# A change to a kernel

A Trainium2 kernel in raw Bass. Each change is traced through the code before it is run; then its result is given, and at the end why.

## The inputs

From the reference program:

~~~python
kernel_name = 'mk_gps_d1_gnn_r8_240d61'
~~~

The reference program's inputs, by name, type and shape:

~~~text
x: float32 [12500, 256]
src: int32 [212500]
dst: int32 [212500]
edge_weight: float32 [212500]
L0_gnn_W_l: float32 [256, 256]
L0_gnn_b_l: float32 [256]
L0_gnn_W_r: float32 [256, 256]
L0_mix_wq: float32 [256, 256]
L0_mix_bq: float32 [256]
L0_mix_wk: float32 [256, 256]
L0_mix_bk: float32 [256]
L0_mix_wv: float32 [256, 256]
L0_mix_bv: float32 [256]
L0_mix_wo: float32 [256, 256]
L0_mix_bo: float32 [256]
L0_ffn_Wr: float32 [256, 8]
L0_ffn_br: float32 [8]
L0_ffn_W1: float32 [8, 256, 512]
L0_ffn_b1: float32 [8, 512]
L0_ffn_W2: float32 [8, 512, 256]
L0_ffn_b2: float32 [8, 256]
L0_ffn_gamma: float32 [256]
L0_ffn_beta: float32 [256]
~~~

## The kernel

This version passes the check below. Parts that the changes do not touch are left out, as marked.

~~~python
import math
from contextlib import ExitStack
import concourse.bass as bass
from concourse import mybir
F32 = mybir.dt.float32
F16 = mybir.dt.float16
F32R = mybir.dt.float32r
I32 = mybir.dt.int32
ALU = mybir.AluOpType
ACT = mybir.ActivationFunctionType
AX = mybir.AxisListType
P = 128
EPS = 1e-5
def wait(eng, sem, value):
    if not (isinstance(value, int) and value <= 0):
        eng.wait_ge(sem, value)
def build_layer(nc, x, src, dst, W_l, b_l, W_r, wq, bq, wk, bk, wv, bv, wo, bo,
                Wr, br, W1, b1, W2, b2, gamma, beta, out):
    N, D = x.shape
    E = src.shape[0]
    NE, _, F = W1.shape
    C = D // P
# ... lines 23 to 25 left out
    QT = 4
    QR = QT * P
    NQ = N // QR
    TAIL = N - NQ * QR
    TAILS = [min(P, TAIL - P * s) for s in range(math.ceil(TAIL / P))]
    BN = 2 * P
    NB = math.ceil(N / BN)
# ... lines 33 to 36 left out
    TCOLS = NB * TB
    BATCH = [(0, 4), (4, 8), (8, 13), (13, 17), (17, 21), (21, 25), (25, 30), (30, 34)]
    NBT = len(BATCH)
    SLOTS = TB // 2
# ... lines 41 to 46 stand in the diff
    KEY_QUADS = [3 - b % 2 for b in range(DELAY)]
    KEYS_OF = [list(range(sum(KEY_QUADS[:b]), sum(KEY_QUADS[:b + 1]))) for b in range(DELAY)]
    assert sum(KEY_QUADS) == NQ + 1
    PARTS = 2
    XS = 2048.0
    RING = 12992
# ... lines 53 to 55 left out
    RUNS = [(k, k + LO.count(LO[k])) for k in range(TB) if k == 0 or LO[k] != LO[k - 1]]
# ... lines 57 to 59 left out
    assert all(len(set(LO[k0:k1])) == 1 for k0, k1 in BATCH)
    CAP = float(math.ceil(N * 1.25 / NE))
    GW = D + 4
    GT = math.ceil(N / P)
    assert TAIL > 0 and len(TAILS) == 2 and NQ % 2 == 0 and NB % 2 == 1 and BN * (NB - 1) == NQ * QR
# ... lines 65 to 68 left out
    with ExitStack() as ctx:
        def sb(name, shape, dtype=F32):
            return ctx.enter_context(nc.sbuf_tensor(name, shape, dtype))
        def sem(name):
            return ctx.enter_context(nc.semaphore(name))
        YT = NB * C * BN - (BN - TAIL)
        yT = sb("yT", [P, YT])
        with nc.sbuf_tensor("mats", [P, 6 * C * D], F32) as mats, nc.sbuf_tensor("edges", [P, 2 * TCOLS], F32) as edges, \
                nc.sbuf_tensor("ring", [P, RING], F32) as ring:
            pass
        W1_lo_t = sb("W1_lo_t", [P, 2 * C * F], F32R)
        sb("rest_of_mats", [P, 6 * C * D - 2 * C * F])
        W2_lo_t = sb("W2_lo_t", [P, NF * D], F32R)
        sb("rest_of_edges", [P, 2 * TCOLS - NF * D])
        HS = 4
        PART_WORDS = 2 * C * F + NF * D + 4 * C * QR + 2 * HS * QR
        parts = sb("parts", [P, PART_WORDS], F32R)
        sb("rest_of_ring", [P, RING - PART_WORDS])
        ohh = sb("ohh", [P, SLOTS * WIN], F16)
        work = sb("work", [P, 9 * 512])
        blo_b, gamma_b, beta_b = sb("blo_b", [P, 2 * D]), sb("gamma_b", [P, D]), sb("beta_b", [P, D])
        M_s, KS_s = sb("M_s", [P, C, D]), sb("KS_s", [P, C, P])
        Wr_s = sb("Wr_s", [P, C, NE])
        bq_c, bq1_c = sb("bq_c", [P, C]), sb("bq1_c", [P, C])
        br_r = sb("br_r", [1, NE])
        ident, ones = sb("ident", [P, P]), sb("ones", [P, P])
        minus_h = sb("minus_h", [P, P], F16)
        iota_f = sb("iota_f", [P, WIN + STRIP])
        rstd_a, nmr_a = sb("rstd_a", [P, (NQ + 1) * QT]), sb("nmr_a", [P, (NQ + 1) * QT])
        ysum = sb("ysum", [P, C, NB])
        flag = sb("flag", [1, 1], I32)
        cntp = sb("cntp", [P, 1])
        idxb = sb("idxb", [P, 2 * TB], I32)
        mv, bst = sb("mv", [P, 2 * QT, 2]), sb("bst", [P, 2 * QT, 6])
        rstd2, nmr2 = sb("rstd2", [P, QT]), sb("nmr2", [P, QT])
        cnts = sb("cnts", [P, 2])
        idx = edges[:, 0:TCOLS].bitcast(I32)
# ... lines 106 to 111 left out
        msgs = ring[:, 0:MSGS].bitcast(F16).rearrange("p (k r) -> p k r", r=SLOT)
        strips = ring[:, MSGS:MSGS + KEPT * SW].rearrange("p (n d) -> p n d", d=SW)
        assert MSGS + KEPT * SW <= RING
        oh = ohh[:, :].rearrange("p (k w) -> p k w", w=WIN)
        at = {"yT": DELAY * C * BN, "ring": 0}
        def early(n, whole="yT"):
# ... lines 118 to 124 stand in the diff
        kb1 = [early(2 * D) for _ in range(2)]
        ek = [early(2 * D) for _ in range(2)]
        phi = early(QT * D).rearrange("p (s d) -> p s d", d=D)
        kx_s = early(C * KXW).rearrange("p (c d) -> p c d", c=C)
        kxT = early(C * D).rearrange("p (c d) -> p c d", c=C)
        ks_r = early(D)[0:1, :]
        kvT = early(C * P).rearrange("p (c d) -> p c d", c=C)
        inside = [early(TCOLS) for _ in range(2)]
        raw = inside[0][:, 0:NCH * P].bitcast(I32).rearrange("p (c e) -> p c e", e=P)
        rawf = inside[1][:, 0:NCH * P].rearrange("p (c e) -> p c e", e=P)
        offs = early(TCOLS, "ring").bitcast(I32)
        b1k_b = early(D)
        bv_r = early(D)[0:1, :]
        mask = early(P)
        warm = early(1)
        iota_i = early(WIN, "ring").bitcast(I32)
        zeros = early(GW, "ring")
        wraw = [early(C * D).rearrange("p (c d) -> p c d", c=C) for _ in range(2)]
        g_parts = early(PARTS * D // 2, "ring").bitcast(F16)
        g_row = early(GW, "ring")
        g_src = early(1, "ring").bitcast(I32)
        g_dst = early(1, "ring")
        g_dsts = early(P, "ring")
        g_same = early(P, "ring")
        g_before = early(P, "ring")
        g_later = early(P, "ring")
        g_dup, g_pad, g_dup2, g_gap, g_dump = (early(1, "ring") for _ in range(5))
        g_dump_i, g_to = early(1, "ring").bitcast(I32), early(1, "ring").bitcast(I32)
        g_sum = early(GW, "ring")
        g_back = early(GW, "ring")
        g_cnt = early(1, "ring")
        g_mean = early(D, "ring")
        g_out = early(PARTS * D // 2, "ring").bitcast(F16)
        g_node_i, g_node = early(NB, "ring").bitcast(I32), early(NB, "ring")
        g_p, g_ra, g_rb = (early(1, "ring") for _ in range(3))
        assert at["yT"] <= YT and at["ring"] <= RING
        xr0, xn2, xT2, pq, qb, aggS, rl, x1, yr = (work[:, n * 512:(n + 1) * 512] for n in range(9))
        XR1 = MSGS + KEPT * SW
        xr = [xr0, ring[:, XR1:XR1 + 2 * D]]
        assert XR1 + 2 * D <= RING
        late_at = [0, PART_WORDS]
        def late(n, dtype=F32):
            k = 0 if dtype == F32R else 1
            late_at[k] += n
            return (parts, ring)[k][:, late_at[k] - n:late_at[k]]
# ... lines 170 to 176 left out
        y_hi, y_lo = ([late(C * QR, F32R).rearrange("p (c t) -> p c t", c=C) for _ in range(2)] for _ in range(2))
        h_hi, h_lo = ([late(QR, F32R) for _ in range(HS)] for _ in range(2))
        h_full = [late(QR), M_s[:, :, :].rearrange("p c d -> p (c d)")]
        rt = late(16 * NE)[0:1, :].rearrange("a (r n) -> a r n", n=NE)
        ysr, mean_c, gate_b = (late(C) for _ in range(3))
        gates, pick = late(2)[0:1, :], late(2)[0:1, :].bitcast(I32)
        b1_c = late(2 * FC).rearrange("p (e f) -> p e f", e=2)
        assert late_at[0] == PART_WORDS and late_at[1] <= RING
        z = [t.rearrange("p (s d) -> p s d", d=D)
             for t in (mats[:, 2 * C * F:2 * C * F + QT * D], edges[:, NF * D:NF * D + QT * D])]
# ... lines 187 to 189 left out
        y_in = [work[:, u * QT * D:(u + 1) * QT * D].rearrange("p (s d) -> p s d", d=D) for u in range(2)]
        x1_in = [work[:, (2 + u) * QT * D:(3 + u) * QT * D].rearrange("p (s d) -> p s d", d=D) for u in range(2)]
        pa = ctx.enter_context(nc.psum_tensor("pa", [P, 2, 512], F32))
        pc = ctx.enter_context(nc.psum_tensor("pc", [P, 2, 512], F32))
# ... lines 194 to 200 stand in the diff
            xr_loaded0 xr_loaded1 xn2_ready xt2_turned xt2_ready q_made eq_made phq_made nrm_made nrm_eps nrm_rec qhat_made
            cnt_max cnt_rec based o_made rl_made x1_made d_rstd d_stats
            y_made yt_turned yt_ready x1_stored y_stored
            route_step route_exp logits_made ysum_made mean_made picked gates_made gates_spread gates_taken
# ... lines 205 to 213 left out
        def quad_io(eng, table, tile, q, signal, store):
            if isinstance(q, int) and q == NQ:
                pairs = [(tile[0:n, t, :], table[q * QR + t * P:q * QR + t * P + n, :]) for t, n in enumerate(TAILS)]
            else:
                pairs = [(tile[:, :, :], quad_rows(table, q))]
            for a, b in pairs:
                (eng.dma_start(b, a) if store else eng.dma_start(a, b)).then_inc(signal, 16)
        def quad_dmas(q, u):
            if isinstance(q, int) and q == NQ:
                return 16 * (NQ // 2 + len(TAILS))
            return (q - u) * 8 + 16
        def block_io(eng, table, tile, d, signal, store):
            t3 = tile.rearrange("p (s d) -> p s d", d=D)
            if isinstance(d, int) and d == NB - 1:
                pairs = [(t3[0:n, t, :], table[d * BN + t * P:d * BN + t * P + n, :]) for t, n in enumerate(TAILS)]
            else:
                pairs = [(t3, table[bass.ds(d * BN, BN), :].rearrange("(s p) d -> p s d", p=P))]
            for a, b in pairs:
# ... lines 232 to 239 stand in the diff
            return TABLE[n] if n <= NQ else n - NQ - 1
        def stores_before(n):
            return 16 * (n // XB) + (16 if n % XB == 0 and n > 0 else 0)
        def table_stored(eng):
            for m in range(XB):
                eng.wait_ge(s[f"xn_stored{m}"], stores_before(m + XB * len(range(m, NQ + 1, XB))))
# ... lines 246 to 277 left out
            if isinstance(b, int) and b == NB - 1:
                return 16 * ((k1 - k0) * b + len(batch_tiles(b, q)))
            return 16 * (k1 - k0) * (b + 1)
        def is_int(v, n):
# ... lines 282 to 293 stand in the diff
        ROUTE_EXP = (3, 7, 21)
        W_LOADS, B_LOADS = 16 * 6, 16 * 7
        NG = math.ceil(NCH / 4)
        def hbank(f):
            return (pa if f % 4 < 2 else pc)[:, f % 2, :]
        def y_quad(part, q):
            at = q * 2 * C * BN
            if is_int(q, NQ):
                return [(part[:, c, 0:TAIL], yT[:, at + c * BN:at + c * BN + TAIL]) for c in range(C)]
            return [(part.rearrange("p c (b t) -> p b c t", b=2),
                     yT[:, bass.ds(at, 2 * C * BN)].rearrange("p (b c t) -> p b c t", b=2, c=C))]
# ... lines 305 to 319 left out
        while reached < BN:
            k = LO.index(max(lo for lo in LO if lo <= reached))
            COVER.append((k, reached, min(LO[k] + WIN, BN) - reached))
            assert 0 < COVER[-1][2] <= P and (reached >= TAIL or k < LAST)
# ... lines 324 to 326 left out
        def general_pool(pool):
# ... lines 328 to 335 left out
            with pool.Fori(0, ET) as t:
                pool.wait_ge(s["g_src_set"], t + 1)
                pool.sem_inc(s["waits_taken"], 1)
# ... lines 339 to 343 left out
                pool.sem_inc(s["waits_taken"], 1)
                pool.indirect_dma_start(out=sum_rows[:, :], out_offset=bass.IndirectOffsetOnAxis(ap=g_to, axis=0),
                                        in_=g_sum, in_offset=None, compute_op=ALU.add).then_inc(s["g_added"], 16)
# ... lines 347 to 358 left out
            pool.sem_inc(s["g_done"], 1)
# ... lines 360 to 366 left out
        def general_dve(dve):
# ... lines 368 to 374 left out
            with dve.Fori(0, ET) as t:
                V.tensor_tensor(g_dst, rel[:, bass.ds(t, 1)], offs[:, bass.ds(t, 1)], ALU.add)
# ... lines 377 to 383 left out
                V.tensor_tensor(g_row[:, 0:D], g_parts[:, 0:D], g_parts[:, D:2 * D], ALU.add)\
                    .then_inc(s["g_row_made"], 1)
                V.tensor_tensor(g_before, g_same, g_later, ALU.mult)
# ... lines 387 to 393 left out
                V.scalar_tensor_tensor(out=g_to, in0=g_gap, scalar=g_dup2, in1=g_dst, op0=ALU.mult, op1=ALU.add)\
# ... lines 395 to 398 left out
            with dve.Fori(0, GT) as t:
# ... lines 400 to 404 left out
                V.tensor_scalar(g_mean, g_back[:, 0:D], g_cnt, None, ALU.mult).then_inc(s["g_mean_step"], 1)
# ... lines 406 to 418 left out
            V.tensor_scalar(g_p, g_dump, float(GT * P), None, ALU.subtract)
            V.tensor_copy(g_node, g_node_i).then_inc(s["g_index"], 1)
            dve.wait_ge(s["g_index"], 1)
            for i, (k, node, n) in enumerate(COVER):
                V.tensor_scalar(idx3[:, :, k], g_node, float(node), N - 1.0, ALU.add, ALU.min)
                V.tensor_scalar(g_ra, g_p, float(n), None, ALU.is_lt)
                V.tensor_scalar(g_rb, g_p, node - LO[k] + 1.0, None, ALU.add).then_inc(s["g_index"], 1)
                dve.wait_ge(s["g_index"], 4 * i + 2)
                V.tensor_tensor(g_rb, g_rb, g_ra, ALU.mult).then_inc(s["g_index"], 1)
                dve.wait_ge(s["g_index"], 4 * i + 3)
                V.tensor_scalar(g_rb, g_rb, -1.0, None, ALU.add).then_inc(s["g_index"], 1)
# ... lines 430 to 436 left out
        def _(sp):
            def edge_list(lst):
                full, rest = (NCH - 1) * P, ET - (NCH - 1) * P
                sp.dma_start(raw[:, 0:NCH - 1, :], lst[0:full * P].rearrange("(c p e) -> p c e", p=P, e=P))\
                    .then_inc(s["raw_loaded"], 16)
                sp.dma_start(raw[0:rest - 1, NCH - 1, :], lst[full * P:(ET - 1) * P].rearrange("(p e) -> p e", e=P))\
                    .then_inc(s["raw_loaded"], 16)
# ... lines 444 to 454 stand in the diff
            for t, v in ((blo_b[:, 0:D], b_l), (blo_b[:, D:2 * D], bo), (gamma_b, gamma), (beta_b, beta)):
                sp.dma_start(t[:, :], v.partition_broadcast(P)).then_inc(s["biases_loaded"], 16)
            for t, v in ((bv_r, bv), (br_r, br)):
                sp.dma_start(t[:, :], v.rearrange("(a n) -> a n", a=1)).then_inc(s["biases_loaded"], 16)
            sp.dma_start(bq_c[:, :], bq.rearrange("(c p) -> p c", p=P), allow_slow_non_contiguous=True)\
                .then_inc(s["biases_loaded"], 16)
# ... lines 461 to 467 stand in the diff
                    sp.wait_ge(s["raw_padded"], 2)
                    edge_list(src)
            store_parts(NQ)
            if_general(sp, general_sp)
# ... lines 472 to 474 left out
            for kq in range(NQ + 1 - XB):
                sp.wait_ge(s["xn_ready"], NQ + kq + 2)
                load_x(NQ + 1 + XB + kq)
# ... lines 478 to 490 left out
            for n, e in enumerate(chosen):
# ... lines 492 to 499 left out
            for n, e in enumerate(chosen):
# ... lines 501 to 504 left out
            def stage5(q, u):
                if is_int(q, 0):
                    for v in range(2):
                        quad_io(sp, y_rows, y_in[v], v, s[f"yin_loaded{v}"], False)
                        quad_io(sp, x1_rows, x1_in[v], v, s[f"yin_loaded{v}"], False)
                sp.wait_ge(s["fin_made"], q + 1)
                quad_io(sp, out, x1_in[u], q, s[f"out_stored{u}"], True)
                if not (isinstance(q, int) and q + 2 > NQ):
                    quad_io(sp, y_rows, y_in[u], q + 2, s[f"yin_loaded{u}"], False)
                    sp.wait_ge(s[f"out_stored{u}"], quad_dmas(q, u))
                    quad_io(sp, x1_rows, x1_in[u], q + 2, s[f"yin_loaded{u}"], False)
# ... lines 516 to 519 left out
        def _(pool):
# ... lines 521 to 523 left out
            pool.affine_select(out=ident[:, :], in_=ident[:, :], compare_op=ALU.not_equal, fill=1.0, base=0,
                               pattern=[[-1, P]], channel_multiplier=1).then_inc(s["ident_set"], 1)
            for k0, k1 in RUNS:
                pool.iota(offs[:, :].rearrange("p (b k) -> p b k", k=TB)[:, :, k0:k1], pattern=[[BN, NB], [0, k1 - k0]],
# ... lines 528 to 533 stand in the diff
                if is_int(b, NB):
                    return
                for q in range(NBT):
                    if not batch_tiles(b, q):
                        continue
                    pool.wait_ge(s["idx_ready"], NBT * b + q + 1)
                    wait(pool, s["batch_used"], NBT * b + q - AHEAD + 1)
                    pool.sem_inc(s["waits_taken"], 1)
# ... lines 542 to 548 left out
        def _(act):
            def tiles_of(q):
                return list(enumerate(TAILS)) if q == NQ else [(t, P) for t in range(QT)]
            def normalise(n):
                q = quad_of(n)
                act.wait_ge(s["p1_stats"], GROUP_OF[n] + 1)
# ... lines 555 to 561 stand in the diff
                act.wait_ge(s["xn_ready"], n + 1)
                act.wait_ge(s["half_ready"], n + 1)
                if n >= XB:
                    act.wait_ge(s[f"xn_stored{n % XB}"], stores_before(n))
                for v, r in whole(quad_of(n)):
                    ins = nc.scalar.activation(xp[n % XB][0:r, v, 0:D], xnb[n % XB][0:r, v, 0:D], ACT.Copy)
                ins.then_inc(s["hi_made"], 1)
            def second_part(n):
                act.wait_ge(s["lo_left"], n + 1)
                for h, v, r in halves(quad_of(n)):
                    ins = nc.scalar.activation(xp[n % XB][0:r, v, D:2 * D],
                                               pair(pd[:, 2 * (n % 2) + h, :])[0:r, 0:v.stop - v.start, :], ACT.Copy)
                ins.then_inc(s["lo_made"], 1)
            def key_rows(kq):
                if kq > NQ:
                    return
# ... lines 578 to 588 stand in the diff
                act.wait_ge(s["xt_turned"], kq + 1)
                w = TAIL if kq == NQ else QR
                nc.scalar.activation(xTb[kq % 2][:, :, 0:w], pd[:, 0:2, 0:w], ACT.Copy).then_inc(s["xt_made"], 1)
            def exp_keys(kq):
# ... lines 593 to 617 left out
            def block_tiles(d):
                return list(enumerate(TAILS)) if is_int(d, NB - 1) else [(0, P), (1, P)]
            def block_xn(b, u):
                act.wait_ge(s[f"xr_loaded{u}"], xr_dmas(b, u))
                wait(act, s["based"], b)
                for t, n in block_tiles(b):
                    col = b * 2 + t
                    ins = nc.scalar.activation(xn2[0:n, t * D:(t + 1) * D], xr[u][0:n, t * D:(t + 1) * D], ACT.Identity,
                                               bias=nmr_a[0:n, bass.ds(col, 1)], scale=rstd_a[0:n, bass.ds(col, 1)])
# ... lines 627 to 642 left out
            def block_queries(b):
                act.wait_ge(s["q_made"], b + 1)
                wait(act, s["qhat_made"], b)
# ... lines 646 to 649 left out
                for c in range(C):
                    ins = nc.scalar.activation(qb[:, c * BN:(c + 1) * BN], pd[:, 1, c * BN:(c + 1) * BN],
                                               ACT.Identity, bias=bq1_c[:, c:c + 1])
                ins.then_inc(s["eq_made"], 1)
            def rectified(d):
                act.wait_ge(s["o_made"], d + 1)
                wait(act, s["x1_made"], d)
                nc.scalar.activation(pair(rl), pd[:, 2:4, 0:D], ACT.Relu).then_inc(s["rl_made"], 1)
            def block_y(d):
                act.wait_ge(s["d_stats"], d + 1)
                wait(act, s["y_stored"], 16 * d)
                wait(act, s["yt_turned"], d)
                for t, n in block_tiles(d):
                    ins = nc.scalar.activation(yr[0:n, t * D:(t + 1) * D], x1[0:n, t * D:(t + 1) * D], ACT.Identity,
                                               bias=nmr2[0:n, t:t + 1], scale=rstd2[0:n, t:t + 1])
                ins.then_inc(s["y_made"], 1)
            def block_yT(d):
                act.wait_ge(s["yt_turned"], d + 1)
                w = TAIL if is_int(d, NB - 1) else BN
                for c in range(C):
                    ins = nc.scalar.activation(yT[:, bass.ds(d * C * BN + c * BN, w)], pd[:, 1, c * BN:c * BN + w],
# ... lines 671 to 698 left out
            def copy_sums(d):
                act.wait_ge(s["agg_taken"], d + 1)
                wait(act, s["o_made"], d)
                nc.scalar.activation(aggS, yT[:, d * C * BN:(d + 1) * C * BN], ACT.Copy).then_inc(s["agg_copied"], 1)
# ... lines 703 to 774 left out
            def hidden(q, f):
                w = TAIL if is_int(q, NQ) else QR
                act.wait_ge(s["h_made"], NF * q + f + 1)
                wait(act, s["hl_made"], NF * q + f - 1)
# ... lines 779 to 781 left out
                if f == HS - 1:
                    wait(act, s["o5_made"], 2 * q)
                else:
                    wait(act, s["l2_done"], l2_chunks(q, f - HS))
# ... lines 786 to 792 left out
            def normalise_z(q, u):
                act.wait_ge(s["f_stats"], q + 1)
                for t, n in (enumerate(TAILS) if is_int(q, NQ) else [(t, P) for t in range(QT)]):
                    ins = nc.scalar.activation(z[u][0:n, t, :], z[u][0:n, t, :], ACT.Identity,
# ... lines 797 to 808 left out
        def _(pe):
            mm = nc.tensor.matmul
            def key_tiles(kq, pr):
                return (list(enumerate(TAILS)) if kq == NQ else [(t, P) for t in range(QT)])[2 * pr:2 * pr + 2]
            def turn_rows(kq):
                pe.wait_ge(s["xn_ready"], NQ + kq + 2)
                if kq == 0:
                    pe.wait_ge(s["lo_made"], NQ + 1)
                for pr in range(2):
                    for t, n in key_tiles(kq, pr):
                        for c in range(C):
                            ins = nc.tensor.transpose(pd[:, c, t * P:t * P + n], xnb[kq % 2][0:n, t, c * P:(c + 1) * P],
                                                      ident[0:n, 0:n])
                ins.then_inc(s["xt_turned"], 1)
            def keys(kq, pr, b):
                if not key_tiles(kq, pr):
                    return
                if pr == 0:
                    pe.wait_ge(s["xt_made"], kq + 1)
                else:
                    wait(pe, s["agg_taken"], b if kq > KEYS_OF[b][0] else b - 1)
# ... lines 830 to 834 left out
            def add_keys(kq, pr):
# ... lines 836 to 838 left out
                for t, n in key_tiles(kq, pr):
                    for c in range(C):
                        ins = mm(pc[:, c, 0:KXW], phi[0:n, t, c * P:(c + 1) * P], xnb[kq % 2][0:n, t, :],
                                 start=kq == 0 and t == 0, stop=kq == NQ and t == len(TAILS) - 1)
                if pr == 1 or kq == NQ:
                    ins.then_inc(s["kx_done"], 1)
            def turn_list(n, groups):
                pe.wait_ge(s["raw_float"], n + 1)
                for g in groups:
                    wait(pe, s["raw_taken"], NG * n + g - 1)
# ... lines 849 to 854 left out
            def low_parts(g):
                for n in TABLE_GROUPS[g]:
                    pe.wait_ge(s["hi_made"], n + 1)
                    wait(pe, s["lo_made"], n - 1)
                    for h, v, r in halves(quad_of(n)):
# ... lines 860 to 862 left out
                    ins.then_inc(s["lo_left"], 1)
# ... lines 864 to 877 left out
            for g in range(len(TABLE_GROUPS)):
# ... lines 879 to 909 left out
            def turn_xn(d):
                pe.wait_ge(s["xn2_ready"], d + 1)
                wait(pe, s["nrm_eps"], d)
                for h in range(2):
                    n = TAILS[h] if is_int(d, NB - 1) else P
# ... lines 915 to 918 left out
            def queries(d, o):
                pe.wait_ge(s["xt2_ready"], d + 1)
                wait(pe, s["yt_ready"], d - 1)
# ... lines 922 to 934 left out
            def product(a, w, at, d, h, last=False):
                for c in range(C):
                    ins = mm(pd[:, 2 + h, at:at + D], a[:, c * BN + h * P:c * BN + (h + 1) * P], w[:, c, :],
                             start=False, stop=last and c == C - 1, skip_group_check=True)
                return ins
            def base(d, h, u):
                if is_int(d, 0):
                    pe.wait_ge(s["m_taken"], 1)
                wait(pe, s["x1_made"], d)
# ... lines 944 to 948 left out
                n = TAILS[h] if is_int(d, NB - 1) else P
# ... lines 950 to 969 left out
            def turn_y(d):
# ... lines 971 to 973 left out
                for h in range(2):
                    n = TAILS[h] if is_int(d, NB - 1) else P
# ... lines 976 to 979 left out
            def turn_sums(d, u, to):
                pe.wait_ge(s["strips_scaled"], d + 1)
                wait(pe, s["agg_taken"], d)
# ... lines 983 to 1006 left out
            def key_work(b, k, u):
                for j, kq in enumerate(KEYS_OF[b]):
# ... lines 1009 to 1045 left out
            def stage3(b, u):
# ... lines 1047 to 1055 left out
                for q in range(NBT):
                    ks = batch_tiles(b, q)
                    for k in ks:
# ... lines 1059 to 1071 left out
                        if begins:
                            wait(pe, s["strip_taken"], NS * b + t)
# ... lines 1074 to 1092 left out
            def layer1(q, u, f):
# ... lines 1094 to 1099 left out
                wait(pe, s["h_act"], NF * q + f - 3)
# ... lines 1101 to 1105 left out
            def layer2(q, u, f):
# ... lines 1107 to 1109 left out
                if f == 0:
                    wait(pe, s["z_made"], 2 * q - 2)
                tiles = list(enumerate(TAILS)) if is_int(q, NQ) else [(t, P) for t in range(QT)]
# ... lines 1113 to 1135 left out
        def _(dve):
            V = nc.vector
            V.memset(minus1[:, :], -1.0)
            dve.wait_ge(s["ident_set"], 2)
# ... lines 1140 to 1145 stand in the diff
            for u in range(2):
                V.memset(xnb[u][:, :, D:KXW], 1.0)
            V.memset(ones[:, :], 1.0).then_inc(s["mask_step"], 1)
            dve.wait_ge(s["mask_step"], 1)
# ... lines 1150 to 1153 left out
            def row_stats(tiles, r, done, value, rs, nm, fill=(), factor=1.0):
                wait(dve, s[done], value - 1)
                for t, (v, n) in enumerate(tiles):
                    ins = V.bn_stats(bst[0:n, t, :], v)
                ins.then_inc(s[r], 1)
                dve.wait_ge(s[r], STATS_STEPS * (value - 1) + 1)
                dve.sem_inc(s["waits_taken"], 1)
                for t, (v, n) in enumerate(tiles):
                    ins = V.bn_aggr(mv[0:n, t, :], bst[0:n, t, :])
                ins.then_inc(s[r], 1)
                dve.wait_ge(s[r], STATS_STEPS * (value - 1) + 2)
                k = len(tiles)
                v, h, ys, yi = nv[:, 0:k], nh[:, 0:k], rs, ny[:, 0:k]
                chain, count = [STATS_STEPS * (value - 1) + 2], [0]
                def then(ins):
                    chain[0] = chain[0] + 1
                    count[0] += 1
                    ins.then_inc(s[r], 1)
                    for at_step, work in fill:
                        if at_step == count[0]:
                            work()
                    dve.wait_ge(s[r], chain[0])
                then(V.tensor_scalar(v, mv[:, 0:k, 1], EPS, factor ** -2, ALU.add, ALU.mult))
                then(V.tensor_scalar(h.bitcast(I32), v.bitcast(I32), 1, None, ALU.logical_shift_right))
                then(V.tensor_scalar(yi.bitcast(I32), h.bitcast(I32), -1.0, float(0x5F3759DF), ALU.mult, ALU.add))
                for n in range(NEWTON):
                    then(V.tensor_tensor(h, yi, yi, ALU.mult))
                    then(V.scalar_tensor_tensor(out=h, in0=h, scalar=-0.5, in1=v, op0=ALU.mult, op1=ALU.mult))
                    then(V.scalar_tensor_tensor(out=ys if n == NEWTON - 1 else yi, in0=h, scalar=1.5, in1=yi,
                                                op0=ALU.add, op1=ALU.mult))
                V.scalar_tensor_tensor(out=nm, in0=mv[:, 0:k, 0], scalar=-1.0, in1=rs, op0=ALU.mult, op1=ALU.mult)\
                    .then_inc(s[done], 1)
            def add_bias(q, pr):
                if pr == 0:
                    wait(dve, s["phi_made"], 2 * q)
# ... lines 1189 to 1191 left out
                V.tensor_tensor(pair(kb1[pr]), pair(pd[:, 2 + pr, :]), bc(b1k_b[:, :], 2), ALU.add)\
                    .then_inc(s["kb_made"], 1)
            def feature(q, pr):
                if pr == 1 and q == NQ:
                    return
                dve.wait_ge(s["ek_made"], 2 * q + pr + 1)
# ... lines 1198 to 1211 stand in the diff
                    dve.wait_ge(s["p1_stats"], g + 1)
# ... lines 1213 to 1219 stand in the diff
                dve.wait_ge(s["raw_loaded"], 48 * (n + 1))
                V.tensor_copy(rawf, raw).then_inc(s["raw_float"], 1)
                if n == 0:
# ... lines 1223 to 1236 left out
            def lists(g):
# ... lines 1238 to 1245 left out
                if g == 8:
# ... lines 1247 to 1249 left out
                    V.tensor_scalar(bq1_c[:, :], bq_c[:, :], 1.0, None, ALU.add)
# ... lines 1251 to 1253 left out
                if g == 9:
                    dve.wait_ge(s["mask_step"], 2)
                    V.scalar_tensor_tensor(out=inside[1], in0=rel, scalar=WIN - 1.0, in1=inside[0], op0=ALU.is_le,
                                           op1=ALU.mult).then_inc(s["mask_step"], 1)
                if g == 10:
                    dve.wait_ge(s["mask_step"], 3)
                    V.tensor_reduce(cntp[:, :], inside[1], AX.X, ALU.add).then_inc(s["flag_sum"], 1)
                if g == 12:
                    dve.wait_ge(s["flag_added"], 1)
                    V.tensor_scalar(flag[:, :], pa[0:1, 0, 0:1], float(E), None, ALU.is_lt).then_inc(s["flag_set"], 1)
            dve.wait_ge(s["iota_set"], 1)
            V.tensor_copy(iota_f[:, WIN:WIN + STRIP], iota_i[:, 0:STRIP])
# ... lines 1266 to 1273 stand in the diff
            dve.wait_ge(s["p1_stats"], len(TABLE_GROUPS))
            dve.wait_ge(s["xn_ready"], NQ + 1)
            V.tensor_scalar(rstd_a[:, 0:GT], rstd_a[:, 0:GT], 1.0 / XS, None, ALU.mult)
            V.tensor_scalar(nmr_a[:, 0:GT], nmr_a[:, 0:GT], 1.0 / XS, None, ALU.mult).then_inc(s["rows_unscaled"], 1)
# ... lines 1278 to 1282 left out
            def key_matrices():
# ... lines 1284 to 1287 left out
                for c in range(C):
                    V.tensor_scalar(KS_s[:, c, :], mask, kx_s[:, c, D:D + 1], None, ALU.mult)
# ... lines 1290 to 1293 left out
                V.tensor_tensor(kvT, pair(pd[:, 2, 0:C * P]), bc(mask, 2), ALU.mult).then_inc(s["kv_taken"], 1)
# ... lines 1295 to 1297 left out
            def one_hots(b, q):
# ... lines 1299 to 1301 left out
                wait(dve, s["batch_used"], NBT * b + q - NBT // 2 + 1)
# ... lines 1303 to 1308 left out
            def join_strips(d, u):
# ... lines 1310 to 1313 left out
                V.tensor_tensor(own[low, :, 0:D + 1], own[low, :, 0:D + 1], strips[low, NS * u:NS * u + 3:2, 0:D + 1], ALU.add)\
                    .then_inc(s["halves_added"], 1)
                for g in range(1 if last else 2):
                    V.tensor_tensor(own[high, g, 0:D + 1], own[high, g, 0:D + 1],
                                    strips[high, (NS * u + 2 * g + 2) % KEPT, 0:D + 1], ALU.add)\
                        .then_inc(s["halves_added"], 1)
                dve.wait_ge(s["halves_added"], 3 * d + (2 if last else 3))
                V.tensor_scalar(cnts[:, :], own[:, :, D], 1.0, XS, ALU.max, ALU.mult).then_inc(s["cnt_max"], 1)
# ... lines 1322 to 1324 left out
            def take_sums(d):
                wait(dve, s["o_made"], d)
                wait(dve, s["x1_made"], d)
                dve.wait_ge(s["agg_made"], d + 1)
                V.tensor_copy(aggS, pc[:, 1, :]).then_inc(s["agg_taken"], 1)
            def middle(d):
                dve.wait_ge(s["rl_made"], d + 1)
                wait(dve, s["x1_stored"], 16 * d)
                wait(dve, s["y_made"], d)
                V.tensor_tensor(pair(x1), pair(rl), pd[:, 2:4, D:2 * D], ALU.add).then_inc(s["x1_made"], 1)
            def middle_stats(d):
                dve.wait_ge(s["x1_made"], d + 1)
                rows = TAILS if is_int(d, NB - 1) else [P, P]
                row_stats([(x1[0:n, t * D:(t + 1) * D], n) for t, n in enumerate(rows)],
# ... lines 1339 to 1343 left out
            def normalise_queries(b):
                dve.wait_ge(s["nrm_made"], b + 1)
                V.tensor_scalar(qb, pd[:, 0, :], 1e-6, None, ALU.add).then_inc(s["nrm_eps"], 1)
# ... lines 1347 to 1349 left out
                V.tensor_tensor(pq, pq, qb, ALU.mult).then_inc(s["qhat_made"], 1)
# ... lines 1351 to 1371 left out
            def keep_sums(d, turned):
                dve.wait_ge(s["agg_made"], d + 1)
                V.tensor_copy(yT[:, d * C * BN:(d + 1) * C * BN], turned).then_inc(s["agg_taken"], 1)
# ... lines 1375 to 1433 left out
            V.tensor_reduce(ysr[:, :], ysum[:, :, :], AX.X, ALU.add).then_inc(s["ysum_made"], 1)
            dve.wait_ge(s["ysum_made"], 1)
            V.tensor_scalar(mean_c[:, :], ysr[:, :], 1.0 / N, None, ALU.mult).then_inc(s["mean_made"], 1)
            V.tensor_copy(rt[:, R_IO, :], iota_f[0:1, 0:NE])
            steps = [0]
            def step(ins):
                steps[0] += 1
                ins.then_inc(s["route_step"], 1)
                dve.wait_ge(s["route_step"], steps[0])
            def row(n, w=NE, at=0):
                return rt[:, n, at:at + w]
            dve.wait_ge(s["logits_made"], 1)
            step(V.tensor_tensor(row(R_LG), pd[0:1, 0, 0:NE], br_r[:, :], ALU.add))
            step(V.tensor_reduce(row(R_MX1, 1), row(R_LG), AX.X, ALU.max))
            step(V.tensor_scalar(row(R_MX1, 1), row(R_MX1, 1), -1.0, None, ALU.mult))
            assert steps[0] == ROUTE_EXP[0]
            dve.wait_ge(s["route_exp"], 1)
            step(V.reciprocal(row(R_S1, 1), row(R_S1, 1)))
            step(V.tensor_scalar(row(R_RW), row(R_E1), row(R_S1, 1), CAP / N, ALU.mult, ALU.min))
            step(V.tensor_reduce(row(R_MX2, 1), row(R_RW), AX.X, ALU.max))
            step(V.tensor_scalar(row(R_MX2, 1), row(R_MX2, 1), -1.0, None, ALU.mult))
            assert steps[0] == ROUTE_EXP[1]
            dve.wait_ge(s["route_exp"], 2)
            step(V.reciprocal(row(R_S2, 1), row(R_S2, 1)))
            step(V.tensor_scalar(row(R_W), row(R_E2), row(R_S2, 1), None, ALU.mult))
            step(V.tensor_reduce(row(R_M, 1), row(R_W), AX.X, ALU.max))
            def first_at(values, largest, n):
                step(V.tensor_scalar(row(R_T), values, largest, float(NE), ALU.is_lt, ALU.mult))
                step(V.tensor_tensor(row(R_U), row(R_T), row(R_IO), ALU.add))
                step(V.tensor_reduce(row(R_I, 1, n), row(R_U), AX.X, ALU.min))
            first_at(row(R_W), row(R_M, 1), 0)
            step(V.tensor_scalar(row(R_T), row(R_IO), row(R_I, 1), -2.0, ALU.is_equal, ALU.mult))
            step(V.tensor_tensor(row(R_W2), row(R_W), row(R_T), ALU.add))
            step(V.tensor_reduce(row(R_M, 1, 1), row(R_W2), AX.X, ALU.max))
            first_at(row(R_W2), row(R_M, 1, 1), 1)
            step(V.tensor_tensor(row(R_M, 1, 2), row(R_M, 1, 1), row(R_M, 1, 0), ALU.subtract))
            V.tensor_copy(pick[:, :], row(R_I, 2)).then_inc(s["picked"], 1)
            step(V.tensor_scalar(row(R_G, 1, 2), row(R_M, 1, 2), 1.0, None, ALU.mult))
            assert steps[0] == ROUTE_EXP[2]
            dve.wait_ge(s["route_exp"], 3)
            step(V.tensor_scalar(row(R_G, 1), row(R_G, 1, 1), 1.0, None, ALU.add))
            step(V.reciprocal(gates[:, 0:1], row(R_G, 1)))
            V.tensor_tensor(gates[:, 1:2], gates[:, 0:1], row(R_G, 1, 1), ALU.mult).then_inc(s["gates_made"], 1)
# ... lines 1477 to 1479 left out
            def split_y(q, u):
                dve.wait_ge(s["yh_made"], q + 1)
                for (out, v), (hi, _) in zip(y_quad(y_lo[u], q), y_quad(y_hi[u], q)):
# ... lines 1483 to 1489 left out
            def split_w2(e):
                dve.wait_ge(s[f"w2_loaded{e}"], 16)
                fs = slice(e * FC, (e + 1) * FC)
                V.tensor_scalar(W2_hi[:, fs, :], W2_s[:, fs, :], gate_b[:, e:e + 1], None, ALU.mult)\
                    .then_inc(s["w2_hi_made"], 1)
                dve.wait_ge(s["w2_hi_made"], e + 1)
                V.scalar_tensor_tensor(out=W2_lo[:, fs, :], in0=W2_s[:, fs, :], scalar=gate_b[:, e:e + 1],
                                       in1=W2_hi[:, fs, :], op0=ALU.mult, op1=ALU.subtract).then_inc(s["w2_split"], 1)
            def mix_b2():
                dve.wait_ge(s["b2_loaded"], 32)
                V.tensor_scalar(b2a, b2_b[:, 0, :], gate_b[:, 0:1], None, ALU.mult).then_inc(s["mask_step"], 1)
                dve.wait_ge(s["mask_step"], 4)
                V.scalar_tensor_tensor(out=b2m, in0=b2_b[:, 1, :], scalar=gate_b[:, 1:2], in1=b2a, op0=ALU.mult,
                                       op1=ALU.add).then_inc(s["b2_made"], 1)
# ... lines 1504 to 1510 left out
            def tiles_of(q):
                return list(enumerate(TAILS)) if is_int(q, NQ) else [(t, P) for t in range(QT)]
            def pre_add(q, u):
# ... lines 1514 to 1516 left out
                V.tensor_tensor(y_in[u][:, 0:n, :], y_in[u][:, 0:n, :], bc(b2m[:, :], n), ALU.add)\
                    .then_inc(s["yb_made"], 1)
            def add_beta(q, u):
                n = len(tiles_of(q))
                V.tensor_tensor(x1_in[u][:, 0:n, :], x1_in[u][:, 0:n, :], bc(beta_b[:, :], n), ALU.add)\
                    .then_inc(s["xb_made"], 1)
            def add_y(q, u):
                dve.wait_ge(s["yb_made"], q + 1)
                wait(dve, s["fin_made"], q - 1)
                pairs = len(tiles_of(q)) // 2
                for pr in range(pairs):
                    dve.wait_ge(s["o5_made"], 2 * q + pr + 1)
                    V.tensor_tensor(z[u][:, 2 * pr:2 * pr + 2, :], pair(pd[:, 2 * u + pr, :]),
                                    y_in[u][:, 2 * pr:2 * pr + 2, :], ALU.add).then_inc(s["z_made"], 1)
            def stats_z(q, u, fill=()):
                tiles = tiles_of(q)
                dve.wait_ge(s["z_made"], 2 * q + len(tiles) // 2)
                wait(dve, s["zn_made"], q)
                row_stats([(z[u][0:n, t, :], n) for t, n in tiles], "f_rstd", "f_stats", q + 1,
                          rstd2[:, 0:len(tiles)], nmr2[:, 0:len(tiles)], fill)
            def scale_z(q, u):
                n = len(tiles_of(q))
                dve.wait_ge(s["zn_made"], q + 1)
                V.tensor_tensor(z[u][:, 0:n, :], z[u][:, 0:n, :], bc(gamma_b[:, :], n), ALU.mult).then_inc(s["f_scaled"], 1)
            def finish(q, u):
# ... lines 1542 to 1544 left out
                V.tensor_tensor(x1_in[u][:, 0:n, :], x1_in[u][:, 0:n, :], z[u][:, 0:n, :], ALU.add)\
# ... lines 1546 to 1591 left out
~~~

## The check

Each version is built for the chip and then run in the instruction-level simulator with its race detector on. The run must end, and the outputs must be finite and agree with the reference within bounds. A version can fail by a data race, a semaphore race, a deadlock, NaN or inf, wrong values, a read of memory that it has not written, or a refusal by the build. The simulator fills memory that was never written with NaN and refuses most reads of bytes that still belong to an earlier tile. The race detector takes semaphore waits and drains, with what follows from them, as order. Queue order serves between TensorE's matmuls and transposes, except in the row-tile case below; on another engine it does not order a compute instruction's write after an earlier compute instruction's read, whatever the distance. It also counts as data races, when nothing orders them, two engines on one PSUM bank and 32-partition quadrant, reads included; two matmuls from different row tiles of one tiling mode into one bank and quadrant; and two Pool instructions in which different Q7 cores both read or both write the same 16 partitions, the cores being counted from each operand's start partition. A wait on an engine's compute instruction covers its earlier compute instructions. Most reads of SBUF or PSUM bytes last written under another tensor's name are refused, padding included.

## Change 1, to the kernel above

~~~diff
--- before.py
+++ after.py
@@ -41,6 +41,7 @@
     AHEAD = NBT
     DELAY = 10
     XB = 4
+    XI = 6
     TABLE = [NQ] + list(range(NQ))
     TABLE_GROUPS = [(0,), (1,)] + [(n, n + 1) for n in range(2, NQ, 2)] + [(NQ,)]
     GROUP_OF = {n: g for g, ns in enumerate(TABLE_GROUPS) for n in ns}
@@ -118,7 +119,7 @@
             at[whole] += n
             return (yT if whole == "yT" else ring)[:, at[whole] - n:at[whole]]
         KXW = D + 1
-        xin = [early(QT * D).rearrange("p (s d) -> p s d", d=D) for _ in range(XB)]
+        xin = [early(QT * D, whole).rearrange("p (s d) -> p s d", d=D) for whole in ["ring"] + ["yT"] * XB + ["ring"]]
         xnb = [early(QT * KXW).rearrange("p (s d) -> p s d", d=KXW) for _ in range(XB)]
         xTb = [early(C * QR).rearrange("p (c t) -> p c t", c=C) for _ in range(2)]
         xp = [early(QT * PARTS * D // 2, "ring").bitcast(F16).rearrange("p (s d) -> p s d", d=PARTS * D) for _ in range(XB)]
@@ -194,7 +195,7 @@
         pd = ctx.enter_context(nc.psum_tensor("pd", [P, 4, 512], F32))
         names = """waits_taken iota_set iota_float iota_placed mask_step wk_loaded consts_set ident_set raw_padded raw_loaded raw_float raw_turned raw_taken
             flag_sum flag_added flag_set w_loaded biases_loaded wlr_turned wlr_taken bias1_set
-            x_loaded0 x_loaded1 x_loaded2 x_loaded3 p1_rstd p1_stats rows_unscaled half_ready hi_made lo_left lo_made xn_ready xn_stored0 xn_stored1 xn_stored2 xn_stored3 xt_turned xt_made
+            x_loaded0 x_loaded1 x_loaded2 x_loaded3 x_loaded4 x_loaded5 p1_moments p1_step p1_stats rows_unscaled half_ready hi_made lo_left lo_made xn_ready xn_stored0 xn_stored1 xn_stored2 xn_stored3 xt_turned xt_made
             k_made kb_made ek_made phi_made kx_done kx_taken kxT_made kxT_taken kv_made kv_taken m_made m_taken
             idx_ready gathered0 gathered1 gathered2 gathered3 gathered4 gathered5
             gathered6 gathered7 oh_ready batch_used strip_taken halves_added strips_scaled agg_made agg_taken agg_copied
@@ -232,8 +233,10 @@
                 (eng.dma_start(b, a) if store else eng.dma_start(a, b)).then_inc(signal, 16)
         def block_dmas(d):
             return 16 * (d + len(TAILS)) if isinstance(d, int) and d == NB - 1 else 16 * (d + 1)
+        def x_slot(n):
+            return n % XI if n <= NQ else 1 + (n - NQ - 1) % XB
         def x_dmas(n):
-            return 16 * (n // XB + 1) + sum(16 for tail in (0, 2 * NQ + 1) if tail <= n and tail % XB == n % XB)
+            return sum(32 if quad_of(m) == NQ else 16 for m in range(n + 1) if x_slot(m) == x_slot(n))
         def xr_dmas(d, u):
             return 16 * (d // 2 + len(TAILS)) if isinstance(d, int) and d == NB - 1 else 8 * d + (16 - 8 * u)
         def quad_of(n):
@@ -282,12 +285,17 @@
             return isinstance(v, int) and v == n
         def whole(q):
             return [(slice(t, t + 1), n) for t, n in enumerate(TAILS)] if is_int(q, NQ) else [(slice(0, QT), P)]
+        def group_rows(g):
+            return [(n, t, r) for n in TABLE_GROUPS[g]
+                    for t, r in (enumerate(TAILS) if quad_of(n) == NQ else [(t, P) for t in range(QT)])]
         def halves(q):
             if is_int(q, NQ):
                 return [(t, slice(t, t + 1), n) for t, n in enumerate(TAILS)]
             return [(h, slice(2 * h, 2 * h + 2), P) for h in range(2)]
         minus1 = sb("minus1", [P, 1])
         nv, nh, ny = (sb(n, [P, 2 * QT]) for n in ("nv", "nh", "ny"))
+        moments = sb("moments", [P, 2, 2 * QT, 2])
+        pv, ph, py = (sb(n, [P, 2 * QT]) for n in ("pv", "ph", "py"))
         NEWTON = 3
         STATS_STEPS = 5 + 3 * NEWTON
         (R_LG, R_E1, R_RW, R_E2, R_W, R_T, R_W2, R_IO, R_MX1, R_S1, R_MX2, R_S2, R_M, R_I, R_G, R_U) = range(16)
@@ -444,11 +452,11 @@
                 sp.dma_start(raw[rest - 1:rest, NCH - 1, 0:E - (ET - 1) * P],
                              lst[(ET - 1) * P:E].rearrange("(a e) -> a e", a=1)).then_inc(s["raw_loaded"], 16)
             def load_x(n):
-                quad_io(sp, x, xin[n % XB], quad_of(n), s[f"x_loaded{n % XB}"], False)
+                quad_io(sp, x, xin[x_slot(n)], quad_of(n), s[f"x_loaded{x_slot(n)}"], False)
             def store_parts(n):
                 sp.wait_ge(s["lo_made"], n + 1)
                 quad_io(sp, xn_table, xp[n % XB], quad_of(n), s[f"xn_stored{n % XB}"], True)
-            for n in range(XB):
+            for n in range(XI):
                 load_x(n)
             sp.wait_ge(s["raw_padded"], 1)
             edge_list(dst)
@@ -461,7 +469,8 @@
             for q in range(NQ + 1):
                 sp.wait_ge(s["xn_ready"], q + 1)
                 sp.wait_ge(s["half_ready"], q + 1)
-                load_x(q + XB)
+                if q + XI <= NQ + XB:
+                    load_x(q + XI)
                 if q > 0:
                     store_parts(q - 1)
                 if q == 3:
@@ -528,6 +537,30 @@
                           base=LO[k0], channel_multiplier=0).then_inc(s["iota_set"], 1)
             for t, m in ((wq_s, wq), (wv_s, wv), (wo_s, wo), (wraw[0], W_l), (wraw[1], W_r), (Wr_s, Wr)):
                 pool.dma_start(t[:, :, :], m.rearrange("(c p) n -> p c n", p=P)).then_inc(s["w_loaded"], 16)
+            POOL_STEPS = 3 + 3 * NEWTON
+            def inverse_roots(g):
+                w = len(group_rows(g))
+                at = quad_of(TABLE_GROUPS[g][0]) * QT
+                v, h, y, ys = pv[:, 0:w], ph[:, 0:w], py[:, 0:w], rstd_a[:, at:at + w]
+                count = [0]
+                def step(ins):
+                    count[0] += 1
+                    ins.then_inc(s["p1_step"], 1)
+                    pool.wait_ge(s["p1_step"], POOL_STEPS * g + count[0])
+                pool.wait_ge(s["p1_moments"], 2 * g + 2)
+                step(pool.tensor_scalar(v, moments[:, g % 2, 0:w, 1], EPS, XS ** -2, ALU.add, ALU.mult))
+                step(pool.tensor_scalar(h.bitcast(I32), v.bitcast(I32), 1, None, ALU.logical_shift_right))
+                step(pool.tensor_scalar(y.bitcast(I32), h.bitcast(I32), -1.0, float(0x5F3759DF), ALU.mult, ALU.add))
+                for n in range(NEWTON):
+                    step(pool.tensor_tensor(h, y, y, ALU.mult))
+                    step(pool.scalar_tensor_tensor(out=h, in0=h, scalar=-0.5, in1=v, op0=ALU.mult, op1=ALU.mult))
+                    step(pool.scalar_tensor_tensor(out=ys if n == NEWTON - 1 else y, in0=h, scalar=1.5, in1=y,
+                                                   op0=ALU.add, op1=ALU.mult))
+                assert count[0] == POOL_STEPS
+                pool.scalar_tensor_tensor(out=nmr_a[:, at:at + w], in0=moments[:, g % 2, 0:w, 0], scalar=-1.0, in1=ys,
+                                          op0=ALU.mult, op1=ALU.mult).then_inc(s["p1_stats"], 1)
+            for g in range(len(TABLE_GROUPS)):
+                inverse_roots(g)
             if_general(pool, general_pool)
             table_stored(pool)
             def stage3(b, u):
@@ -555,7 +588,7 @@
                 wait(act, s["lo_made"], n - XB + 1)
                 for t, r in tiles_of(q)[1 if q == NQ else 2:]:
                     col = q * QT + t
-                    ins = nc.scalar.activation(xnb[n % XB][0:r, t, 0:D], xin[n % XB][0:r, t, :], ACT.Identity,
+                    ins = nc.scalar.activation(xnb[n % XB][0:r, t, 0:D], xin[x_slot(n)][0:r, t, :], ACT.Identity,
                                                bias=nmr_a[0:r, col:col + 1], scale=rstd_a[0:r, col:col + 1])
                 ins.then_inc(s["xn_ready"], 1)
             def first_part(n):
@@ -578,11 +611,11 @@
                 load = NQ + 1 + kq
                 act.wait_ge(s["rows_unscaled"], 1)
                 act.wait_ge(s["lo_made"], NQ + 1)
-                act.wait_ge(s[f"x_loaded{load % XB}"], x_dmas(load))
+                act.wait_ge(s[f"x_loaded{x_slot(load)}"], x_dmas(load))
                 wait(act, s["kx_done"], kq - 1)
                 for t, n in tiles_of(kq):
                     col = kq * QT + t
-                    ins = nc.scalar.activation(xnb[kq % 2][0:n, t, 0:D], xin[load % XB][0:n, t, :], ACT.Identity,
+                    ins = nc.scalar.activation(xnb[kq % 2][0:n, t, 0:D], xin[x_slot(load)][0:n, t, :], ACT.Identity,
                                                bias=nmr_a[0:n, col:col + 1], scale=rstd_a[0:n, col:col + 1])
                 ins.then_inc(s["xn_ready"], 1)
             def take_turned(kq):
@@ -1140,6 +1173,7 @@
             V.tensor_scalar(minus_h[:, :], ident[:, :], -1.0, None, ALU.mult)
             V.memset(zeros[:, :], 0.0)
             V.memset(mv[:, :, :], 1.0)
+            V.memset(moments[:, :, :, :], 1.0)
             V.memset(mask, 0.0)
             V.memset(rel[:, NCH * P:TCOLS], -1.0)
             V.memset(idx[:, NCH * P:TCOLS], 0)
@@ -1198,14 +1232,18 @@
                 V.scalar_tensor_tensor(out=phi[:, 2 * pr:2 * pr + 2, :], in0=pair(ek[pr]), scalar=1.0,
                                        in1=pair(kb1[pr]), op0=ALU.min, op1=ALU.max).then_inc(s["phi_made"], 1)
             def group_stats(g):
-                quads = [quad_of(n) for n in TABLE_GROUPS[g]]
-                rows = [(xin[n % XB][0:r, t, :], r) for n, q in zip(TABLE_GROUPS[g], quads)
-                        for t, r in (enumerate(TAILS) if q == NQ else [(t, P) for t in range(QT)])]
+                rows = group_rows(g)
                 for n in TABLE_GROUPS[g]:
-                    dve.wait_ge(s[f"x_loaded{n % XB}"], x_dmas(n))
-                at_q = quads[0] * QT
-                row_stats(rows, "p1_rstd", "p1_stats", g + 1,
-                          rstd_a[:, at_q:at_q + len(rows)], nmr_a[:, at_q:at_q + len(rows)], (), XS)
+                    dve.wait_ge(s[f"x_loaded{x_slot(n)}"], x_dmas(n))
+                wait(dve, s["p1_stats"], g - 1)
+                for t, (n, at, r) in enumerate(rows):
+                    ins = V.bn_stats(bst[0:r, t, :], xin[x_slot(n)][0:r, at, :])
+                ins.then_inc(s["p1_moments"], 1)
+                dve.wait_ge(s["p1_moments"], 2 * g + 1)
+                dve.sem_inc(s["waits_taken"], 1)
+                for t, (n, at, r) in enumerate(rows):
+                    ins = V.bn_aggr(moments[0:r, g % 2, t, :], bst[0:r, t, :])
+                ins.then_inc(s["p1_moments"], 1)
             def half_rows(g):
                 for n in TABLE_GROUPS[g]:
                     q = quad_of(n)
@@ -1213,7 +1251,7 @@
                     wait(dve, s["lo_made"], n - XB + 1)
                     for t in range(1 if q == NQ else 2):
                         col = q * QT + t
-                        ins = V.tensor_scalar(xnb[n % XB][:, t, 0:D], xin[n % XB][:, t, :], rstd_a[:, col:col + 1],
+                        ins = V.tensor_scalar(xnb[n % XB][:, t, 0:D], xin[x_slot(n)][:, t, :], rstd_a[:, col:col + 1],
                                               nmr_a[:, col:col + 1], ALU.mult, ALU.add)
                     ins.then_inc(s["half_ready"], 1)
             def float_list(n):
@@ -1266,8 +1304,10 @@
             V.tensor_copy(iota_f[:, 0:WIN], iota_i).then_inc(s["iota_float"], 1)
             for g in range(len(TABLE_GROUPS)):
                 group_stats(g)
-                half_rows(g)
+                if g > 0:
+                    half_rows(g - 1)
                 lists(g)
+            half_rows(len(TABLE_GROUPS) - 1)
             dve.wait_ge(s["wk_loaded"], 32)
             V.tensor_scalar(b1k_b[:, :], b1k_b[:, :], 1.0, None, ALU.add).then_inc(s["bias1_set"], 1)
             dve.wait_ge(s["bias1_set"], 1)
~~~

### Trace

1. The hunks in order.
   - `XI = 6` adds two input slots.
   - `xin` becomes six tiles; slots 0 and 5 lie in `ring`, slots 1 to 4 in `yT`.
   - `p1_rstd` gives way to `p1_moments` and `p1_step`; `x_loaded4` and `x_loaded5` appear.
   - `x_slot` is new and `x_dmas` is recomputed.
   - `group_rows`, `moments` [P,2,8,2] and `pv, ph, py` are new.
   - SP loads run six quads ahead.
   - Pool gains `inverse_roots`, writing `rstd_a` and `nmr_a` and raising `p1_stats`.
   - ACT reads through `x_slot`.
   - DVE gains a memset of `moments`; `group_stats` is rewritten; `half_rows` is delayed by one group.

2. Sizes. `sum(KEY_QUADS) == NQ + 1` with DELAY 10 gives 25, so NQ = 24. TABLE_GROUPS has 2 + 11 + 1 = 14 entries: (0,), (1,), (2,3), ..., (22,23), (24,). `work` holds 512-column pieces and `aggS` spans C*BN = 512, so C = 2 and D = 256. Each xin is 1024 words.

3. Does `ring` overflow? The early pieces there are two xin (2048), four `xp` of 1024 (4096), `offs` 49*34 = 1666, and `zeros` and the `g_` buffers of about 2,400 words together, plus WIN. That is roughly 10,300 words against RING 12992, far enough from the limit. The yT share keeps four xin, so it does not grow. The asserts hold.

4. Are the loads safe in six slots? First trip q = 0: SP waits `xn_ready` 1 and `half_ready` 1, then loads n = 6 into slot 0, last held by n = 0. Middle q = 12: n = 18 into slot 0, after n = 12. At q = 19, n = 25 gives `x_slot` 1, last held by n = 19, and both waits are at 20. The last load in this loop is q = 22, n = 28, slot 4, after n = 22. Then n = 29 reuses slot 1 after `xn_ready` NQ + 2, which covers n = 25. `x_dmas` counts 32 for the two-piece tail at n = 0 and 16 for a full quad. The slots close on the two SP waits.

5. Pool chain. It waits `p1_moments >= 2*g + 2`, which DVE reaches on the last `bn_aggr` of group g. Each step raises `p1_step`, and the following one waits `POOL_STEPS * g + count`, with 12 steps per group. All operands start at partition 0, so each Q7 core stays on its own 16 partitions, and none lies in PSUM. The last instruction reads `moments` and `ys`, not `pv`, so the next group may rewrite `pv`, whose readers were waited for. Whether Pool takes the shift and `scalar_tensor_tensor` forms the Trainium skill does not say in a way that refuses them.

6. Are unused rows written? `V.memset(moments[:, :, :, :], 1.0)` precedes the DVE wait on `mask_step` 1, so tail groups read finite values. `rstd_a` is read by DVE in `half_rows` after `p1_stats`, and by ACT after `p1_stats`. The reads are covered.

7. `moments` reuse. Group g writes half g % 2, last read by Pool in group g-2. `wait(dve, s["p1_stats"], g - 1)` means groups 0 to g-2 are finished. That closes this buffer.

8. `bst` reuse. It has a single copy, [P, 2*QT, 6]. Group g writes `V.bn_stats(bst[0:r, t, :], ...)`; group g-1 read it with `V.bn_aggr(moments[...], bst[0:r, t, :])`. What orders this write after that read? The old `row_stats` followed bn_aggr with `dve.wait_ge(s[r], STATS_STEPS * (value - 1) + 2)` and a waited chain. The new code waits only for `2 * g + 1`, the bn_stats, and never for `2 * g + 2` on DVE.

9. Could other waits supply it? Run g = 0, 1, 2.
   - g = 0: bn_stats, wait 1, bn_aggr raises `p1_moments` to 2; no half_rows; `lists(0)`.
   - g = 1: the `p1_stats` wait is for 0 and is skipped; `x_loaded1` was preloaded with no dependence on DVE. bn_stats rewrites `bst[:, 0, :]`, which bn_aggr of group 0 reads. Then `half_rows(0)` waits `p1_stats >= 1`.
   - g = 2: the wait is `p1_stats >= 1`, which covers bn_aggr of group 0 only. bn_stats rewrites `bst` after bn_aggr of group 1, needing `p1_stats >= 2` or `p1_moments >= 4`, neither taken yet.

10. Middle trip, g = 7 (n = 12, 13): `p1_stats >= 6` covers groups 0 to 5. The x loads follow `half_ready` for n = 6, 7, which is group 4; those rows are issued after bn_aggr of group 5. By these two waits group 6's bn_aggr is still uncovered. Last trip, g = 13: `p1_stats >= 12` covers groups 0 to 11, not 12. So these waits alone do not close the gap on any trip.

11. Could `lists(g)` close it? Part is left out. A wait there would need to be met by something after bn_aggr(g). The printed cases are `mask_step` 2 at g = 9, raised before that group's bn_aggr if it comes from `lists(8)`; `mask_step` 3 at g = 10, raised in `lists(9)`; and `flag_added` at g = 12, following `lists(10)`. None follows its own group's bn_aggr. PE's list turning waits `raw_taken` with one group of slack, so it need not follow the newest copy either. Nothing printed closes the gap on all 13 trips.

12. Does DVE order it by queue? The Trainium skill says the drain between Vector ops is not a data-visibility fence, and the detector does not take queue order for a compute instruction's write after an earlier compute instruction's read outside TensorE. This is therefore a reported race on `bst`.

13. Deadlock through the delayed `half_rows`? PE's `low_parts(g)` needs `hi_made`, hence `half_rows(g)`, which now follows `lists(g)`. If `lists(g)` waits on a PE turn placed after `low_parts(g)`, a cycle would appear. The PE loop body is left out, so this stays open and is only a second risk.

14. Weighing: slots, space, `moments` and the Pool chain hold. The removed wait after bn_aggr leaves single-buffered `bst` rewritten without order, already at group 1 or 2. The forecast is a data race; a hang from the moved half rows is the less supported alternative.

Verdict before the run: it fails with a data race (chance of passing: 13 in 100).

### Result

The version was refused by the build.

~~~text
AssertionError: tensor_scalar on nc.gpsimd: op0=logical_shift_right and op1=bypass must each be one of bypass, add, subtract, mult, max, min, is_equal, is_gt, is_ge, is_le, is_lt, the Pool engine's TENSOR_SCALAR op set (neuron-cc: NCC_IXCG966 "Instruction engine check failed (Pool)"; a bit-vector op pair is a Vector-engine-only form there, NCC_IBIR766). not_equal and the bit-vector ops run on nc.vector.tensor_scalar; divide, pow, mod and abs_max on neither engine's tensor_scalar
  line 1629, in kernel: build_layer(nc, *args, out)
  line 528, in build_layer: @block.gpsimd
  line 563, in _: inverse_roots(g)
  line 552, in inverse_roots: step(pool.tensor_scalar(h.bitcast(I32), v.bitcast(I32), 1, None, ALU.logical_shift_right))
~~~

## Trying a fix

The build stops at `h.bitcast(I32)` in `inverse_roots(g)`: the change moved the Vector chain to Pool, whose `tensor_scalar` set has no `logical_shift_right`; the unset second operation is the harmless `bypass`. Step 5 left this open. The next line converts to fp32 anyway, so `-0.5` times the raw bits plus `0x5F3759DF` gives the seed without a shift; Newton absorbs the rounding. Moving the shift to DVE would return part of the chain. Whether the build takes `scalar_tensor_tensor` on Pool is unshown, so those forms become `mult` and `add` pairs there. A round then has four waited steps and the final product one, hence `3 + 4 * NEWTON`. The `bst` gap of steps 8 and 9 also remains: DVE must wait for `2 * g` before rewriting it.

~~~diff
--- before.py
+++ after.py
@@ -538,5 +538,5 @@
             for t, m in ((wq_s, wq), (wv_s, wv), (wo_s, wo), (wraw[0], W_l), (wraw[1], W_r), (Wr_s, Wr)):
                 pool.dma_start(t[:, :, :], m.rearrange("(c p) n -> p c n", p=P)).then_inc(s["w_loaded"], 16)
-            POOL_STEPS = 3 + 3 * NEWTON
+            POOL_STEPS = 3 + 4 * NEWTON
             def inverse_roots(g):
                 w = len(group_rows(g))
@@ -550,14 +550,14 @@
                 pool.wait_ge(s["p1_moments"], 2 * g + 2)
                 step(pool.tensor_scalar(v, moments[:, g % 2, 0:w, 1], EPS, XS ** -2, ALU.add, ALU.mult))
-                step(pool.tensor_scalar(h.bitcast(I32), v.bitcast(I32), 1, None, ALU.logical_shift_right))
-                step(pool.tensor_scalar(y.bitcast(I32), h.bitcast(I32), -1.0, float(0x5F3759DF), ALU.mult, ALU.add))
+                step(pool.tensor_scalar(y.bitcast(I32), v.bitcast(I32), -0.5, float(0x5F3759DF), ALU.mult, ALU.add))
                 for n in range(NEWTON):
                     step(pool.tensor_tensor(h, y, y, ALU.mult))
-                    step(pool.scalar_tensor_tensor(out=h, in0=h, scalar=-0.5, in1=v, op0=ALU.mult, op1=ALU.mult))
-                    step(pool.scalar_tensor_tensor(out=ys if n == NEWTON - 1 else y, in0=h, scalar=1.5, in1=y,
-                                                   op0=ALU.add, op1=ALU.mult))
+                    step(pool.tensor_tensor(h, h, v, ALU.mult))
+                    step(pool.tensor_scalar(h, h, -0.5, 1.5, ALU.mult, ALU.add))
+                    step(pool.tensor_tensor(ys if n == NEWTON - 1 else y, h, y, ALU.mult))
+                nm = nmr_a[:, at:at + w]
+                step(pool.tensor_tensor(nm, moments[:, g % 2, 0:w, 0], ys, ALU.mult))
                 assert count[0] == POOL_STEPS
-                pool.scalar_tensor_tensor(out=nmr_a[:, at:at + w], in0=moments[:, g % 2, 0:w, 0], scalar=-1.0, in1=ys,
-                                          op0=ALU.mult, op1=ALU.mult).then_inc(s["p1_stats"], 1)
+                pool.tensor_scalar(nm, nm, -1.0, None, ALU.mult).then_inc(s["p1_stats"], 1)
             for g in range(len(TABLE_GROUPS)):
                 inverse_roots(g)
@@ -1237,4 +1237,5 @@
                     dve.wait_ge(s[f"x_loaded{x_slot(n)}"], x_dmas(n))
                 wait(dve, s["p1_stats"], g - 1)
+                wait(dve, s["p1_moments"], 2 * g)
                 for t, (n, at, r) in enumerate(rows):
                     ins = V.bn_stats(bst[0:r, t, :], xin[x_slot(n)][0:r, at, :])
~~~

Every Pool instruction of the chain now uses `mult` or `add`, and each step is waited for under the new count of 15. The added DVE wait is met by that engine's own earlier `bn_aggr`, so it cannot hang, and it orders the rewrite of `bst`. Open risks are the int32 form on Pool, the moved pieces of `ring`, and the delayed `half_rows` against the left-out PE loop. They leave passing somewhat more likely than not. Chance of passing: 62 in 100.

The patched version passed the check.

The run confirms that the build accepts the rewritten Pool chain and that outputs stay within bounds; the patched version was not run on a chip. The shift's removal cures the refusal printed above. No run tested alone the replacement of `scalar_tensor_tensor` or the added `p1_moments` wait. With that wait, `bn_stats` of a group starts only after the previous group's `bn_aggr` has completed. The delayed `half_rows` and the six input slots stay.

## Why change 1 failed

The op set of the engine that issues a `tensor_scalar` decides, and the build's message is where that rule comes from. Before the change the chain ran in `row_stats` through `V`, which is `nc.vector`, so its shift was legal.

A second fault appears in the printed lines, but no run reported it, and left-out lines of `lists(g)` could supply the missing order. Outside TensorE, the check does not take queue order for a compute instruction's write after an earlier compute instruction's read on the same engine; a wait or a drain, or what follows from them, must order it. `row_stats` waited after its `bn_aggr`; the rewritten `group_stats` did not.

On a chip. The build refuses this version, so no program exists and nothing reaches a chip.

The trace in hindsight. Step 5 went wrong. It checked partitions, PSUM and semaphore counts of the Pool chain, then passed over the shift and `scalar_tensor_tensor` forms because nothing it had read refused them. The ops were not tested one by one against Pool. The printed code gave a hint: `row_stats` issues the same shift through `V`, and the change's substance was to carry this chain to another engine. Step 14 then counted the Pool chain as sound, and so forecast a data race where the build refused the version before any run.

The missing order that steps 8 to 12 find on `bst` is, as far as the printed lines show, a second fault. Step 12 goes too far in calling it a reported race: the refused build could not reach it, and the patched version waits there, so no run reported it. Step 11's claim about `raw_taken` rests on lines that are only partly printed. The hang left open in step 13 did not occur in the patched version, which keeps the delayed `half_rows`.

To carry over. When a chain of instructions moves from the Vector engine to Pool, check each instruction form and each ALU op against Pool's own set before tracing order: a bit shift in `tensor_scalar` is Vector-only.
